# A change to a kernel

A Trainium2 kernel in raw Bass for eight cores. Each change is traced through the code before it is run; then its result is given, and at the end why.

## The inputs

From the reference program:

~~~python
kernel_name = 'mk_seq_postln_d1_jaxref_4096_8fc910'
def setup_inputs(seed: int = 0):
    np.random.seed(seed)
    _w = jnp.asarray
    def _L0_attn_setup():
        import jax, jax.numpy as jnp
        import numpy as np
        import math
        D_MODEL = 2048
        D_STATE = 16
        EXPAND = 2
        D_INNER = D_MODEL * EXPAND
        DT_RANK = math.ceil(D_MODEL / 16)
        BATCH, SEQ_LEN = (2, 512)
        key = jax.random.key(seed)
        ks = jax.random.split(key, 6)
        x = jax.random.normal(ks[0], (BATCH, SEQ_LEN, D_INNER), dtype=jnp.float32)
        A_log = jnp.log(jax.random.uniform(ks[1], (D_INNER, D_STATE), minval=0.5, maxval=16.0, dtype=jnp.float32))
        D = jnp.ones((D_INNER,), dtype=jnp.float32)
        x_proj_w = 0.02 * jax.random.normal(ks[2], (DT_RANK + 2 * D_STATE, D_INNER), dtype=jnp.float32)
        dt_init_std = DT_RANK ** (-0.5)
        dt_proj_w = jax.random.uniform(ks[3], (D_INNER, DT_RANK), minval=-dt_init_std, maxval=dt_init_std, dtype=jnp.float32)
        dt = jnp.exp(jax.random.uniform(ks[4], (D_INNER,), dtype=jnp.float32) * (math.log(0.1) - math.log(0.001)) + math.log(0.001))
        dt = jnp.clip(dt, 0.0001, None)
        dt_proj_b = dt + jnp.log(-jnp.expm1(-dt))
        return {'x': x, 'A_log': A_log, 'D': D, 'x_proj_w': x_proj_w, 'dt_proj_w': dt_proj_w, 'dt_proj_b': dt_proj_b}
    _L0_attn_in = _L0_attn_setup()
    def _L0_ffn_setup():
        import jax, jax.numpy as jnp
        import numpy as np
        QMAX = 127.0
        key = jax.random.key(seed)
        k1, k2 = jax.random.split(key)
        input_act = jax.random.normal(k1, (4, 2048, 4096), dtype=jnp.float32)
        weight = jax.random.normal(k2, (4096, 4096), dtype=jnp.float32) * 0.02
        return {'input_act': input_act, 'weight': weight}
    _L0_ffn_in = _L0_ffn_setup()
    _d = {
        "L0_attn_x": _L0_attn_in["x"],
        "L0_attn_A_log": _L0_attn_in["A_log"],
        "L0_attn_D": _L0_attn_in["D"],
        "L0_attn_x_proj_w": _L0_attn_in["x_proj_w"],
        "L0_attn_dt_proj_w": _L0_attn_in["dt_proj_w"],
        "L0_attn_dt_proj_b": _L0_attn_in["dt_proj_b"],
        "L0_ffn_weight": _L0_ffn_in["weight"],
    }
    _x0 = _d["L0_attn_x"]
    _d["L0_attn_x"] = jax.random.normal(jax.random.fold_in(jax.random.key(seed), 1), (4, 2048, 4096), dtype=_x0.dtype)
    del _x0
    return _d
~~~

## The kernel

This version passes the check below. Parts that the changes do not touch are left out, as marked.

~~~python
from contextlib import ExitStack
import numpy as np
import concourse.bass as bass
import concourse.mybir as mybir
from concourse.bass_utils import run_bass_kernel_spmd
F32 = mybir.dt.float32
BF16 = mybir.dt.bfloat16
F16 = mybir.dt.float16
AF = mybir.ActivationFunctionType
OP = mybir.AluOpType
AX = mybir.AxisListType
MAGIC = 1536.0
EPS = 1e-5
def _build(D, P, L, N, R):
    assert D == 4096 and P == 1024 and L == 1024 and N == 16 and R == 128
    T = P + L
    NT = D // 128
    G = NT * N
    NC8 = L // 128
    XP = R + 2 * N
    NB = D // 128
    NJ = D // 512
    nc = bass.Bass("TRN2", target_bir_lowering=False)
    def dram_in(name, shape, dt=F32):
        return nc.dram_tensor(name, shape, dt, kind="ExternalInput").ap()
    xT = dram_in("xT", [D, T])
    x_own = dram_in("x_own", [L, D])
    alog_in = dram_in("alog", [128, NT * N])
    dvec_in = dram_in("dvec", [128, NT])
    dtb_in = dram_in("dtb", [128, NT])
    xpw_in = dram_in("xpw", [128, NT * XP])
    dtw_in = dram_in("dtw", [R, D])
    W_in = dram_in("W", [D, D])
    identb_in = dram_in("identb", [128, 128], BF16)
# ... lines 35 to 41 stand in the diff
    es = ExitStack()
    with es:
        def sem(name):
# ... lines 45 to 51 stand in the diff
        l_ye = sem("l_ye")
        l_dst = [sem(f"l_dst{k}") for k in range(2)]
        l_W = [sem(f"l_W{k}") for k in range(2)]
        l_dch = [sem(f"l_dch{k}") for k in range(4)]
        l_rst = [sem(f"l_rst{k}") for k in range(4)]
# ... lines 57 to 81 stand in the diff
            return stack.enter_context(nc.psum_tensor(name, [128, cols], dt))
        identb = sb(es, "identb_sb", 128, BF16)
        identh = sb(es, "identh_sb", 128, F16)
        identf = sb(es, "identf_sb", 128)
        eps_sb = sb(es, "eps_sb", 1)
# ... lines 87 to 102 left out
        dtin = sb(esAD, "dtin", T, BF16)
        dtw16 = sb(esAD, "dtw16", D, BF16)
        A_sb = sb(esAD, "A_sb", G)
        dtb = sb(esAD, "dtb_sb", NT)
        dvec = sb(esAD, "dvec_sb", NT)
        esX = ExitStack()
        alog = sb(esX, "alog_sb", G)
        xwf = sb(esX, "xwf", NT * XP)
        xw16 = sb(esX, "xw16", NT * XP, BF16)
        dwf = sb(esX, "dwf", D)
        xld = [sb(esX, f"xld{k}", T) for k in range(4)]
        xb = [sb(esX, f"xb{k}", T, BF16) for k in range(4)]
        ps_dtin = pst(esX, "ps_dtin", T)
        ps_bc = pst(esX, "ps_bc", T)
# ... lines 117 to 147 stand in the diff
        xqT = sb(esF, "xqT", NT * L, BF16)
        slab = [sb(esF, f"slab{k}", NT * 512, BF16) for k in range(2)]
        Wn = [sb(esF, f"Wn{k}", D) for k in range(2)]
        ye = sb(esF, "ye", D, BF16)
        qb = [sb(esF, f"qb{k}", D, F16) for k in range(2)]
# ... lines 153 to 155 left out
        sqj = [sb(esF, f"sqj{k}", 512, BF16) for k in range(2)]
        ps_T = [pst(esF, f"ps_T{k}", 1024, F16) for k in range(2)]
        ps_F = [pst(esF, f"ps_F{k}", 512) for k in range(5)]
        ps_W = pst(esF, "ps_W", 512)
        esF.close()
# ... lines 161 to 174 stand in the diff
            return 2 * b + 1 if b < 4 else b + 8
        def kE(tt, grp):
            return 4 * sE(tt) + grp
        def kW(b, grp):
            return 4 * sW(b) + grp
        blk = es.enter_context(nc.Block())
        @blk.sync
        def _(sp):
# ... lines 183 to 185 left out
            sp.dma_start(out=dvec[:], in_=dvec_in[:]).then_inc(l_small, 16)
            sp.dma_start(out=identb[:], in_=identb_in[:]).then_inc(l_small, 16)
            sp.dma_start(out=identh[:], in_=identh_in[:]).then_inc(l_small, 16)
            sp.dma_start(out=identf[:], in_=identf_in[:]).then_inc(l_small, 16)
            for i in range(NT):
                k = i % 4
                if i >= 4:
                    if i % 2 == 0:
                        sp.wait_ge(v_xc, (i - 4) // 2 + 1)
                    else:
                        sp.wait_ge(a_xc, (i - 4) // 2 + 1)
# ... lines 197 to 234 stand in the diff
                    sp.wait_ge(a_q, tt - 1)
                sp.dma_start(out=xe[tt % 2], in_=x_own[tt * 128 : (tt + 1) * 128, :]).then_inc(l_xe[tt % 2], 16)
            def load_y(tt):
                if tt >= 1:
                    sp.wait_ge(v_z, tt)
                sp.dma_start(out=ye[:], in_=yT_hbm[tt * 128 : (tt + 1) * 128, :]).then_inc(l_ye, 16)
            def load_r(tt):
# ... lines 242 to 249 left out
                sp.dma_start(out=rl[tt % 4][:, 0 : D - 512],
                             in_=r_hbm[tt * 128 : (tt + 1) * 128, 0 : D - 512]).then_inc(l_rl[tt % 4], 16)
            load_x(0)
            sp.wait_ge(l_yst[0], 16 * (NT // 2))
            sp.wait_ge(l_yst[1], 16 * (NT // 2))
# ... lines 255 to 268 left out
        def _(pe):
            pe.wait_ge(v_xw, 1)
            for i in range(NT):
# ... lines 272 to 275 left out
                for c in range(T // 512):
                    pe.matmul(ps_dtin[:, c * 512 : (c + 1) * 512], xw16[:, i * XP : i * XP + R],
                              xb[i % 4][:, c * 512 : (c + 1) * 512], start=(i == 0), stop=(i == NT - 1))
                for c in range(T // 512):
                    mm = pe.matmul(ps_bc[0 : 2 * N, c * 512 : (c + 1) * 512],
                                   xw16[:, i * XP + R : (i + 1) * XP],
# ... lines 282 to 289 stand in the diff
                if i == 0 and c == 0:
                    pe.wait_ge(v_dtin, 1)
                    pe.wait_ge(a_dtin, 1)
                    pe.wait_ge(g_dw, 1)
                if 4 * i + c > 0:
# ... lines 295 to 348 stand in the diff
                if n == 0:
# ... lines 350 to 389 stand in the diff
                        pe.wait_ge(v_ev, k // 2)
                    else:
                        pe.wait_ge(a_ev, k // 2)
            def transpose_q(tt, grp):
# ... lines 394 to 397 left out
                for c in range(8):
                    o = (grp * 8 + c) * 128
                    mm = pe.matmul(ps_T[k % 2][:, c * 128 : (c + 1) * 128], qb[sE(tt) % 2][:, o : o + 128], identh[:],
                                   is_transpose=True, start=True, stop=True)
                mm.then_inc(p_T, 1)
            def transpose_W(b, grp):
# ... lines 404 to 407 left out
                for c in range(8):
                    o = (grp * 8 + c) * 128
                    mm = pe.matmul(ps_T[k % 2][:, c * 128 : (c + 1) * 128], qb[sW(b) % 2][:, o : o + 128], identh[:],
                                   is_transpose=True, start=True, stop=True)
                mm.then_inc(p_T, 1)
            def ffn(jg, tt):
# ... lines 414 to 423 left out
                for kt in range(NT):
                    mm = pe.matmul(ps_F[q % 5][:], xqT[:, kt * L + tt * 128 : kt * L + (tt + 1) * 128],
                                   slab[jg % 2][:, kt * 512 : (kt + 1) * 512], start=(kt == 0), stop=(kt == NT - 1))
                mm.then_inc(p_F, 1)
            def spread_scale(jg):
# ... lines 429 to 431 left out
                for c in range(4):
                    b = 4 * jg + c
                    mm = pe.matmul(ps_W[:, c * 128 : (c + 1) * 128], wsc[:, b : b + 1].to_broadcast([128, 128]),
                                   identf[:], is_transpose=True, start=True, stop=True)
                mm.then_inc(p_w, 1)
# ... lines 437 to 462 left out
        def _(act):
# ... lines 464 to 466 left out
            act.activation(alog[:], alog[:], AF.Exp).then_inc(a_A, 1)
            for i in range(1, NT, 2):
# ... lines 469 to 471 left out
                act.activation(xb[i % 4][:], xld[i % 4][:], AF.Copy).then_inc(a_xc, 1)
            act.wait_ge(p_xproj, NT)
            act.activation(dtin[:, 0:1024], ps_dtin[:, 0:1024], AF.Copy).then_inc(a_dtin, 1)
            def exp_dt(i, c):
                act.wait_ge(p_dtp, 4 * i + c + 1)
                if c % 2 == 0 and 2 * i + c // 2 > 0:
                    act.wait_ge(a_ln, 2 * i + c // 2)
                act.activation(ebuf[:, (c % 2) * 512 : (c % 2 + 1) * 512], ps_dt[:], AF.Exp,
                               bias=dtb[:, i : i + 1]).then_inc(a_exp, 1)
# ... lines 481 to 568 stand in the diff
                    act.wait_ge(p_T, 4 * (sE(tt) - 1))
                act.activation(qb[sE(tt) % 2][:].bitcast(BF16), xe[tt % 2], AF.Square,
                               accum_out=dssq[:, tt : tt + 1]).then_inc(a_ssq, 1)
                act.wait_ge(a_ssq, tt + 1)
                act.activation(dlnv[:, tt : tt + 1], dssq[:, tt : tt + 1], AF.Ln, scale=1.0 / D,
                               bias=eps_sb[:]).then_inc(a_rs, 1)
                act.wait_ge(a_rs, 2 * tt + 1)
                act.activation(drstd[:, tt : tt + 1], dlnv[:, tt : tt + 1], AF.Exp, scale=-0.5).then_inc(a_rs, 1)
            def quant_x(tt):
                act.wait_ge(v_qs, tt + 1)
                act.activation(qb[sE(tt) % 2][:], xe[tt % 2], AF.Copy, scale=dqs[:, tt : tt + 1],
                               bias=MAGIC).then_inc(a_q, 1)
            def quant_W(b):
# ... lines 582 to 584 left out
                act.activation(qb[sW(b) % 2][:], Wn[b % 2][:], AF.Copy, scale=wqs[:, b : b + 1],
                               bias=MAGIC).then_inc(a_wq, 1)
# ... lines 587 to 590 left out
            def evac_q(tt, grp):
                k = kE(tt, grp)
                act.wait_ge(p_T, k + 1)
                dst = bass.AP(xqT, grp * 8 * L + tt * 128, [[NT * L, 128], [L, 8], [1, 128]])
                act.activation(dst, ps_T[k % 2][:].rearrange("p (a b) -> p a b", b=128), AF.Copy,
                               bias=-MAGIC).then_inc(a_ev, 1)
            def evac_W(b, grp):
# ... lines 598 to 602 left out
                dst = bass.AP(slab[(b // 4) % 2], grp * 8 * 512 + (b % 4) * 128, [[NT * 512, 128], [512, 8], [1, 128]])
                act.activation(dst, ps_T[k % 2][:].rearrange("p (a b) -> p a b", b=128), AF.Copy,
                               bias=-MAGIC).then_inc(a_ev, 1)
            def scale_rows(jg):
# ... lines 607 to 609 left out
                act.activation(wscR[jg % 2][:], ps_W[:], AF.Copy).then_inc(a_wr, 1)
            def square_r(q):
                jg, tt = divmod(q, NC8)
# ... lines 613 to 615 left out
                src = rl[tt % 4][:, D - 512 : D] if jg == NJ - 1 else dch[q % 4][:]
                act.activation(sqj[q % 2][:], src, AF.Square, accum_out=rssq[:, q : q + 1]).then_inc(a_sq, 1)
            def final_scale(tt):
                f = tt * 8
                act.wait_ge(v_var, tt + 1)
                act.activation(fst[:, f + 4 : f + 5], fst[:, f + 3 : f + 4], AF.Ln, bias=eps_sb[:]).then_inc(a_fr, 1)
                act.wait_ge(a_fr, 2 * tt + 1)
                act.activation(fst[:, f + 5 : f + 6], fst[:, f + 4 : f + 5], AF.Exp, scale=-0.5).then_inc(a_fr, 1)
# ... lines 624 to 626 left out
            act.wait_ge(g_eps, 1)
# ... lines 628 to 670 left out
        def _(v):
            tiny = [0]
            def step(ins):
                ins.then_inc(v_tiny, 1)
# ... lines 675 to 679 left out
            v.tensor_scalar_mul(A_sb[:], alog[:], -1.0).then_inc(v_A, 1)
# ... lines 681 to 684 left out
                v.tensor_copy(xb[i % 4][:], xld[i % 4][:]).then_inc(v_xc, 1)
            v.wait_ge(p_xproj, NT)
            v.wait_ge(g_dw, 1)
            v.wait_ge(a_A, 1)
# ... lines 689 to 736 stand in the diff
                nc.vector.scalar_tensor_tensor(xe[tt % 2], xe[tt % 2], 1.0, ye[:], OP.mult, OP.add,
                                               accum_out=zsum[:, tt : tt + 1]).then_inc(v_z, 1)
                v.wait_ge(v_z, tt + 1)
                v.tensor_scalar_mul(nmean[:, tt : tt + 1], zsum[:, tt : tt + 1], -1.0 / D).then_inc(v_nm, 1)
            def absmax_d(tt):
                v.wait_ge(g_d, tt + 1)
# ... lines 743 to 747 left out
            def act_scale(tt):
                v.wait_ge(a_rs, 2 * tt + 2)
                nc.vector.scalar_tensor_tensor(asc[:, tt : tt + 1], damax[:, tt : tt + 1], 1.0 / 127.0,
                                               drstd[:, tt : tt + 1], OP.mult, OP.mult).then_inc(v_asc, 1)
# ... lines 752 to 759 left out
            def evac_q(tt, grp):
                k = kE(tt, grp)
                v.wait_ge(p_T, k + 1)
                dst = bass.AP(xqT, grp * 8 * L + tt * 128, [[NT * L, 128], [L, 8], [1, 128]])
                v.tensor_scalar_add(dst, ps_T[k % 2][:].rearrange("p (a b) -> p a b", b=128),
                                    -MAGIC).then_inc(v_ev, 1)
            def evac_W(b, grp):
# ... lines 767 to 771 left out
                dst = bass.AP(slab[(b // 4) % 2], grp * 8 * 512 + (b % 4) * 128, [[NT * 512, 128], [512, 8], [1, 128]])
                v.tensor_scalar_add(dst, ps_T[k % 2][:].rearrange("p (a b) -> p a b", b=128),
                                    -MAGIC).then_inc(v_ev, 1)
            def ffn_out(q):
                jg, tt = divmod(q, NC8)
# ... lines 777 to 781 left out
                nc.vector.scalar_tensor_tensor(o16[q % 2][:], ps_F[q % 5][:], asc[:, tt : tt + 1], wscR[jg % 2][:],
                                               OP.mult, OP.mult).then_inc(v_fo, 1)
                v.wait_ge(l_dch[q % 4], 16 * (q // 4 + 1))
                v.wait_ge(v_fo, q + 1)
                dst = dch[q % 4][:]
                if jg == NJ - 1:
                    dst = rl[tt % 4][:, D - 512 : D]
# ... lines 789 to 794 left out
                nc.vector.scalar_tensor_tensor(dst, dch[q % 4][:], drstd[:, tt : tt + 1], o16[q % 2][:],
                                               OP.mult, OP.add, accum_out=rsum[:, q : q + 1]).then_inc(v_r, 1)
            def final_stats(tt):
# ... lines 798 to 800 left out
                step(v.reduce_sum(fst[:, f : f + 1], bass.AP(rsum, tt, [[NC8 * NJ, 128], [NC8, NJ]]), axis=AX.X))
                step(v.tensor_scalar_mul(fst[:, f : f + 1], fst[:, f : f + 1], 1.0 / D))
                step(v.reduce_sum(fst[:, f + 1 : f + 2], bass.AP(rssq, tt, [[NC8 * NJ, 128], [NC8, NJ]]), axis=AX.X))
                step(v.tensor_tensor(fst[:, f + 2 : f + 3], fst[:, f : f + 1], fst[:, f : f + 1], OP.mult))
                nc.vector.scalar_tensor_tensor(fst[:, f + 3 : f + 4], fst[:, f + 1 : f + 2], 1.0 / D,
                                               fst[:, f + 2 : f + 3], OP.mult, OP.subtract).then_inc(v_var, 1)
            def final_norm(tt):
# ... lines 808 to 810 left out
                v.tensor_scalar(rl[tt % 4], rl[tt % 4], fst[:, f : f + 1], fst[:, f + 5 : f + 6],
                                OP.subtract, OP.mult).then_inc(v_n, 1)
# ... lines 813 to 858 left out
            final_norm(NC8 - 2)
            final_norm(NC8 - 1)
        @blk.gpsimd
        def _(g_):
# ... lines 863 to 904 stand in the diff
                g_.wait_ge(g_d, tt + 1)
                g_.dma_start(out=d_hbm[tt * 128 : (tt + 1) * 128, :], in_=xe[tt % 2]).then_inc(l_dst[tt % 2], 16)
            def load_dch(q):
                jg, tt = divmod(q, NC8)
                if q - 4 >= NC8 * (NJ - 1):
                    g_.wait_ge(v_r, q - 3)
                elif q >= 4:
                    g_.wait_ge(l_rst[q % 4], 16 * (q // 4))
                    g_.wait_ge(a_sq, q - 3)
                g_.wait_ge(l_dst[tt % 2], 16 * (tt // 2 + 1))
                g_.dma_start(out=dch[q % 4][:],
                             in_=bass.AP(d_hbm.tensor, tt * 128 * D + jg * 512, [[D, 128], [1, 512]])
                             ).then_inc(l_dch[q % 4], 16)
            def store_r(q):
                jg, tt = divmod(q, NC8)
                g_.wait_ge(v_r, q + 1)
                g_.dma_start(out=bass.AP(r_hbm.tensor, tt * 128 * D + jg * 512, [[D, 128], [1, 512]]),
# ... lines 922 to 938 left out
def kernel(L0_attn_x, L0_attn_A_log, L0_attn_D, L0_attn_x_proj_w,
# ... lines 940 to 944 left out
    N = A_log.shape[1]
    R = np.asarray(L0_attn_dt_proj_w).shape[1]
    P = Tfull // 2
    L = Tfull // 2
    NT = Dm // 128
    key = (Dm, P, L, N, R)
    if key not in _NC_CACHE:
        _NC_CACHE[key] = _build(Dm, P, L, N, R)
# ... lines 953 to 957 left out
    dvec = by_tile(L0_attn_D)
    dtb = by_tile(L0_attn_dt_proj_b)
    xpw = by_tile(np.asarray(L0_attn_x_proj_w, np.float32).T)
    dtw = np.ascontiguousarray(np.asarray(L0_attn_dt_proj_w, np.float32).T)
    Wm = np.ascontiguousarray(np.asarray(L0_ffn_weight, np.float32))
    identb = np.eye(128, dtype=np.float32).astype(ml_dtypes.bfloat16)
    identh = np.eye(128, dtype=np.float16)
    identf = np.eye(128, dtype=np.float32)
    in_maps = []
    for c in range(8):
        b, h = c // 2, c % 2
        xT = np.zeros((Dm, P + L), np.float32)
        if h == 1:
            xT[:, 0:P] = x[b, 0:P].T
        xT[:, P:] = x[b, h * L : (h + 1) * L].T
        in_maps.append({
            "xT": xT, "x_own": np.ascontiguousarray(x[b, h * L : (h + 1) * L]),
            "alog": alog, "dvec": dvec, "dtb": dtb, "xpw": xpw, "dtw": dtw, "W": Wm,
            "identb": identb, "identh": identh, "identf": identf,
# ... lines 977 to 979 left out
    for c in range(8):
        b, h = c // 2, c % 2
        out[b, h * L : (h + 1) * L] = res.results[c]["out"]
    return out
~~~

## The check

Each version is built for the chip and then run in the instruction-level simulator with its race detector on. The run must end, and the outputs must be finite and agree with the reference within bounds. A version can fail by a data race, a semaphore race, a deadlock, NaN or inf, wrong values, a read of memory that it has not written, or a refusal by the build. The simulator fills memory that was never written with NaN and refuses most reads of bytes that still belong to an earlier tile.

## Change 1, to the kernel above

~~~diff
--- before.py
+++ after.py
@@ -35,7 +35,6 @@
     identh_in = dram_in("identh", [128, 128], F16)
     identf_in = dram_in("identf", [128, 128])
     out_hbm = nc.dram_tensor("out", [L, D], F32, kind="ExternalOutput").ap()
-    c_hbm = nc.dram_tensor("c_st", [N, L], BF16).ap()
     yT_hbm = nc.dram_tensor("yT_st", [L, D], BF16).ap()
     d_hbm = nc.dram_tensor("d_st", [L, D], F32).ap()
     r_hbm = nc.dram_tensor("r_st", [L, D], F32).ap()
@@ -45,7 +44,9 @@
             return es.enter_context(nc.semaphore(name))
         l_small, l_xw, l_dw = sem("l_small"), sem("l_xw"), sem("l_dw")
         l_x = [sem(f"l_x{k}") for k in range(4)]
-        l_cst, l_C = sem("l_cst"), sem("l_C")
+        l_w = [sem(f"l_w{k}") for k in range(5)]
+        l_h = [sem(f"l_h{k}") for k in range(6)]
+        l_u = sem("l_u")
         l_xt = [sem(f"l_xt{k}") for k in range(2)]
         l_yst = [sem(f"l_yst{k}") for k in range(2)]
         l_xe = [sem(f"l_xe{k}") for k in range(2)]
@@ -57,25 +58,24 @@
         l_rl = [sem(f"l_rl{k}") for k in range(4)]
         l_out = [sem(f"l_out{k}") for k in range(4)]
         p_xproj, p_bt = sem("p_xproj"), sem("p_bt")
-        p_dtp, p_tr = sem("p_dtp"), sem("p_tr")
-        p_P, p_O, p_ns = sem("p_P"), sem("p_O"), sem("p_ns")
+        p_dtp, p_c, p_O, p_y = sem("p_dtp"), sem("p_c"), sem("p_O"), sem("p_y")
         p_T, p_F, p_w = sem("p_T"), sem("p_F"), sem("p_w")
         v_xw, v_xc, v_A, v_bc, v_dtin = sem("v_xw"), sem("v_xc"), sem("v_A"), sem("v_bc"), sem("v_dtin")
-        v_BT, v_dg = sem("v_BT"), sem("v_dg")
-        v_R, v_P, v_O = sem("v_R"), sem("v_P"), sem("v_O")
+        v_BT, v_dg, v_dD = sem("v_BT"), sem("v_dg"), sem("v_dD")
+        v_R, v_c, v_O = sem("v_R"), sem("v_c"), sem("v_O")
         v_z, v_nm, v_am, v_qs = sem("v_z"), sem("v_nm"), sem("v_am"), sem("v_qs")
         v_wam, v_wqs, v_ev = sem("v_wam"), sem("v_wqs"), sem("v_ev")
         v_tiny = sem("v_tiny")
         v_asc, v_fo, v_r = sem("v_asc"), sem("v_fo"), sem("v_r")
         v_var, v_n = sem("v_var"), sem("v_n")
         a_A, a_xc, a_dtin = sem("a_A"), sem("a_xc"), sem("a_dtin")
-        a_exp, a_ln, a_dd = sem("a_exp"), sem("a_ln"), sem("a_dd")
-        a_E, a_dA, a_y, a_tr = sem("a_E"), sem("a_dA"), sem("a_y"), sem("a_tr")
+        a_exp, a_ln = sem("a_exp"), sem("a_ln")
+        a_E, a_dA, a_y = sem("a_E"), sem("a_dA"), sem("a_y")
         a_ssq, a_rs, a_q = sem("a_ssq"), sem("a_rs"), sem("a_q")
         a_wr = sem("a_wr")
         a_wq, a_ev, a_sq, a_fr = sem("a_wq"), sem("a_ev"), sem("a_sq"), sem("a_fr")
-        g_dw, g_u, g_x, g_c = sem("g_dw"), sem("g_u"), sem("g_x"), sem("g_c")
-        g_dg, g_d, g_eps = sem("g_dg"), sem("g_d"), sem("g_eps")
+        g_dw, g_up, g_uo, g_x, g_w = sem("g_dw"), sem("g_up"), sem("g_uo"), sem("g_x"), sem("g_w")
+        g_d, g_eps = sem("g_d"), sem("g_eps")
         def sb(stack, name, cols, dt=F32, parts=128):
             return stack.enter_context(nc.sbuf_tensor(name, [parts, cols], dt))
         def pst(stack, name, cols, dt=F32):
@@ -117,31 +117,31 @@
         esX.close()
         esD = ExitStack()
         bcS = sb(esD, "bcS", T, BF16, 32)
-        BT = sb(esD, "BT", 2 * NC8 * 32)
-        diagP = sb(esD, "diagP", N * NC8 * 128, BF16)
-        diagO = sb(esD, "diagO", N * NC8 * 128, BF16)
-        Crep = sb(esD, "Crep", N * L, BF16)
+        BT = sb(esD, "BT", 2 * NC8 * 32, BF16)
+        diagB = sb(esD, "diagB", N * NC8 * 128, BF16)
+        diagC = sb(esD, "diagC", N * NC8 * 128, BF16)
         ones = sb(esD, "ones", P, BF16)
         xt = [sb(esD, f"xt{k}", T) for k in range(2)]
         ebuf = sb(esD, "ebuf", 1024)
-        dts = [sb(esD, f"dts{k}", T) for k in range(2)]
+        dts = [sb(esD, f"dts{k}", T) for k in range(3)]
         tot = [sb(esD, f"tot{k}", 1) for k in range(2)]
-        ubuf = sb(esD, "ubuf", T, BF16)
-        uT = [sb(esD, f"uT{k}", T, BF16) for k in range(2)]
+        up = [sb(esD, f"up{k}", P, BF16) for k in range(2)]
+        uo = sb(esD, "uo", L, BF16)
+        uT = [sb(esD, f"uT{k}", L, BF16) for k in range(2)]
         x16 = [sb(esD, f"x16{k}", L, BF16) for k in range(2)]
         dD = [sb(esD, f"dD{k}", 128, BF16) for k in range(2)]
         Er = [sb(esD, f"Er{k}", P, BF16) for k in range(3)]
+        wr = [sb(esD, f"wr{k}", P, BF16) for k in range(5)]
+        wT = [sb(esD, f"wT{k}", P, BF16) for k in range(5)]
         dAr = [sb(esD, f"dAr{k}", L, BF16) for k in range(3)]
-        hr = [sb(esD, f"hr{k}", L, BF16) for k in range(3)]
-        gr = [sb(esD, f"gr{k}", L, BF16) for k in range(3)]
+        hr = [sb(esD, f"hr{k}", L, BF16) for k in range(6)]
+        hT = [sb(esD, f"hT{k}", L, BF16) for k in range(6)]
         carry = sb(esD, "carry", 2 * N)
-        y16 = sb(esD, "y16", L, BF16)
         yT16 = [sb(esD, f"yT16{k}", L, BF16) for k in range(2)]
-        ps_P = pst(esD, "ps_P", P)
-        ps_O = pst(esD, "ps_O", L)
+        ps_O = [pst(esD, f"ps_O{k}", L) for k in range(2)]
         ps_y = pst(esD, "ps_y", L)
         ps_dt = pst(esD, "ps_dt", 512)
-        ps_tr = pst(esD, "ps_tr", 1024, BF16)
+        ps_c = pst(esD, "ps_c", 512)
         esD.close()
         esAD.close()
         esF = ExitStack()
@@ -161,14 +161,12 @@
         xe = [slab[1][:, k * 2 * D : (k + 1) * 2 * D].bitcast(F32) for k in range(2)]
         rl = [Wn[k][:] for k in range(2)]
         rl += [slab[0][:, k * 2 * D : (k + 1) * 2 * D].bitcast(F32) for k in range(2)]
-        tr_at = {("u", 0, 0): 0, ("u", 0, 1): 1}
-        for i in range(NT):
-            if i >= 1:
-                tr_at[("y", i - 1)] = len(tr_at)
-            if i + 1 < NT:
-                tr_at[("u", i + 1, 0)] = len(tr_at)
-                tr_at[("u", i + 1, 1)] = len(tr_at)
-        tr_at[("y", NT - 1)] = len(tr_at)
+        PL = N + 5
+        y_at, c_at = {}, {}
+        for p in range(PL - 3, G):
+            c_at.setdefault(p - PL + 3 + (p % N == 0), []).append(p)
+        for k in range(G):
+            y_at.setdefault(k - k % N + max(k % N + 3, 5 + (k % N) // 2), []).append(k)
         def sE(tt):
             return 2 * tt if tt < 4 else tt + 4
         def sW(b):
@@ -197,38 +195,53 @@
                 sp.dma_start(out=xld[k][:], in_=xT[i * 128 : (i + 1) * 128, :]).then_inc(l_x[k], 16)
                 if i == 3:
                     sp.dma_start(out=dwf[:], in_=dtw_in[:]).then_inc(l_dw, 16)
-            sp.wait_ge(v_bc, 1)
-            sp.dma_start(out=c_hbm[:], in_=bcS[N : 2 * N, P:T]).then_inc(l_cst, 16)
             sp.wait_ge(p_xproj, NT)
             sp.wait_ge(g_dw, 1)
             for i in range(2):
                 sp.dma_start(out=xt[i][:], in_=xT[i * 128 : (i + 1) * 128, :]).then_inc(l_xt[i], 16)
-            sp.wait_ge(l_cst, 16)
-            for q in range(4):
+            def by_piece(t):
+                return t[:].rearrange("p (c d) -> p c d", d=128)
+            def turn_u(i):
+                sp.wait_ge(g_uo, i + 1)
+                if i >= 2:
+                    sp.wait_ge(p_O, N * (i - 1))
+                sp.dma_start(out=by_piece(uT[i % 2]), in_=uo[:], transpose=True).then_inc(l_u, 16)
+            def turn_w(p):
+                sp.wait_ge(g_w, p + 1)
+                if p >= 5:
+                    sp.wait_ge(p_c, p - 4)
+                sp.dma_start(out=by_piece(wT[p % 5]), in_=wr[p % 5][:], transpose=True).then_inc(l_w[p % 5], 16)
+            def turn_h(g):
+                sp.wait_ge(v_O, g + 1)
+                if g >= 6:
+                    sp.wait_ge(p_y, g - 5)
+                sp.dma_start(out=by_piece(hT[g % 6]), in_=hr[g % 6][:], transpose=True).then_inc(l_h[g % 6], 16)
+            def store_y(i):
+                sp.wait_ge(a_y, i + 1)
                 sp.dma_start(
-                    out=Crep[:, q * 4 * L : (q + 1) * 4 * L],
-                    in_=bass.AP(c_hbm.tensor, q * 4 * L, [[0, 128], [1, 4 * L]]),
-                ).then_inc(l_C, 16)
-            for i in range(NT):
-                if i + 2 < NT:
-                    sp.wait_ge(g_x, i + 1)
-                    sp.dma_start(out=xt[i % 2][:],
-                                 in_=xT[(i + 2) * 128 : (i + 3) * 128, :]).then_inc(l_xt[i % 2], 16)
-                if i >= 1:
-                    sp.wait_ge(a_tr, tr_at[("y", i - 1)] + 1)
-                    sp.dma_start(
-                        out=bass.AP(yT_hbm.tensor, (i - 1) * 128, [[D, 128], [128 * D, NC8], [1, 128]]),
-                        in_=yT16[(i - 1) % 2][:],
-                    ).then_inc(l_yst[(i - 1) % 2], 16)
-            i = NT - 1
-            sp.wait_ge(a_tr, tr_at[("y", i)] + 1)
-            sp.dma_start(
-                out=bass.AP(yT_hbm.tensor, i * 128, [[D, 128], [128 * D, NC8], [1, 128]]),
-                in_=yT16[i % 2][:],
-            ).then_inc(l_yst[i % 2], 16)
-            sp.wait_ge(v_O, G)
-            sp.wait_ge(g_c, G)
-            sp.wait_ge(p_ns, G)
+                    out=bass.AP(yT_hbm.tensor, i * 128, [[D, 128], [128 * D, NC8], [1, 128]]),
+                    in_=yT16[i % 2][:],
+                ).then_inc(l_yst[i % 2], 16)
+            turn_u(0)
+            for p in range(PL):
+                turn_w(p)
+            sp.wait_ge(g_x, 1)
+            sp.dma_start(out=xt[0][:], in_=xT[2 * 128 : 3 * 128, :]).then_inc(l_xt[0], 16)
+            for g in range(G):
+                i, n = divmod(g, N)
+                if g + PL < G:
+                    turn_w(g + PL)
+                turn_h(g)
+                if n == 6 and i >= 1:
+                    store_y(i - 1)
+                if n == 8 and i + 1 < NT:
+                    turn_u(i + 1)
+                if n == 9 and i + 3 < NT:
+                    sp.wait_ge(g_x, i + 2)
+                    sp.dma_start(out=xt[(i + 3) % 2][:],
+                                 in_=xT[(i + 3) * 128 : (i + 4) * 128, :]).then_inc(l_xt[(i + 3) % 2], 16)
+            store_y(NT - 1)
+            sp.wait_ge(a_y, NT)
             def load_x(tt):
                 if tt >= 2:
                     sp.wait_ge(l_dst[tt % 2], 16 * (tt // 2))
@@ -282,8 +295,9 @@
                                    xb[i % 4][:, c * 512 : (c + 1) * 512], start=(i == 0), stop=(i == NT - 1))
                 mm.then_inc(p_xproj, 1)
             pe.wait_ge(v_bc, 1)
+            ps_bt = ps_c[:].bitcast(BF16)
             for c in range(2 * NC8):
-                mm = pe.matmul(ps_tr[:, c * 32 : (c + 1) * 32], bcS[:, c * 128 : (c + 1) * 128],
+                mm = pe.matmul(ps_bt[:, c * 32 : (c + 1) * 32], bcS[:, c * 128 : (c + 1) * 128],
                                identb[0:32, 0:32], is_transpose=True, start=True, stop=True)
             mm.then_inc(p_bt, 1)
             def dt_proj(i, c):
@@ -295,54 +309,30 @@
                     pe.wait_ge(a_exp, 4 * i + c)
                 pe.matmul(ps_dt[:], dtw16[:, i * 128 : (i + 1) * 128], dtin[:, c * 512 : (c + 1) * 512],
                           start=True, stop=True).then_inc(p_dtp, 1)
-            def transpose_u(i, half):
-                at = tr_at[("u", i, half)]
-                if at == 0:
+            def last_state(p):
+                i, n = divmod(p, N)
+                if p == 0:
                     pe.wait_ge(v_BT, 1)
-                else:
-                    pe.wait_ge(a_tr, at)
-                pe.wait_ge(g_u, 2 * i + half + 1)
+                if n == 0 and i >= 1:
+                    pe.wait_ge(v_c, i)
+                pe.wait_ge(l_w[p % 5], 16 * (p // 5 + 1))
+                o = (i % 2) * N + n
                 for c in range(NC8):
-                    mm = pe.matmul(ps_tr[:, c * 128 : (c + 1) * 128],
-                                   ubuf[:, half * P + c * 128 : half * P + (c + 1) * 128], identb[:],
-                                   is_transpose=True, start=True, stop=True)
-                mm.then_inc(p_tr, 1)
-            def transpose_y(i):
-                pe.wait_ge(a_tr, tr_at[("y", i)])
-                pe.wait_ge(a_y, i + 1)
-                for c in range(NC8):
-                    mm = pe.matmul(ps_tr[:, c * 128 : (c + 1) * 128], y16[:, c * 128 : (c + 1) * 128],
-                                   identb[:], is_transpose=True, start=True, stop=True)
-                mm.then_inc(p_tr, 1)
-            def dbx_prefix(g):
+                    mm = pe.matmul(ps_c[:, o : o + 1], wT[p % 5][:, c * 128 : (c + 1) * 128],
+                                   BT[:, c * 32 + n : c * 32 + n + 1], start=(c == 0), stop=(c == NC8 - 1))
+                mm.then_inc(p_c, 1)
+            def scan_input(g):
                 i, n = divmod(g, N)
                 if n == 0:
-                    pe.wait_ge(a_tr, tr_at[("u", i, 0)] + 1)
+                    pe.wait_ge(l_u, 16 * (i + 1))
                 if i == 0:
-                    pe.wait_ge(v_dg, n + 1)
-                if g >= 1:
-                    pe.wait_ge(v_P, g)
+                    pe.wait_ge(v_dg, 2 * n + 1)
+                if g >= 2:
+                    pe.wait_ge(v_O, g - 1)
                 for c in range(NC8):
                     o = (n * NC8 + c) * 128
-                    mm = pe.matmul(ps_P[:, c * 128 : (c + 1) * 128], uT[i % 2][:, c * 128 : (c + 1) * 128],
-                                   diagP[:, o : o + 128], start=True, stop=True)
-                mm.then_inc(p_P, 1)
-            def dbx_own(g):
-                i, n = divmod(g, N)
-                if n == 0:
-                    pe.wait_ge(a_tr, tr_at[("u", i, 1)] + 1)
-                if i == 0:
-                    if n < 8:
-                        pe.wait_ge(v_dg, N + n + 1)
-                    else:
-                        pe.wait_ge(g_dg, n - 7)
-                if g >= 1:
-                    pe.wait_ge(v_O, g)
-                for c in range(NC8):
-                    o = (n * NC8 + c) * 128
-                    mm = pe.matmul(ps_O[:, c * 128 : (c + 1) * 128],
-                                   uT[i % 2][:, P + c * 128 : P + (c + 1) * 128],
-                                   diagO[:, o : o + 128], start=True, stop=True)
+                    mm = pe.matmul(ps_O[g % 2][:, c * 128 : (c + 1) * 128], uT[i % 2][:, c * 128 : (c + 1) * 128],
+                                   diagB[:, o : o + 128], start=True, stop=True)
                 mm.then_inc(p_O, 1)
             def sum_states(g):
                 i, n = divmod(g, N)
@@ -350,40 +340,37 @@
                     if i >= 1:
                         pe.wait_ge(a_y, i)
                     pe.wait_ge(g_x, i + 1)
-                    pe.wait_ge(a_dd, i + 1)
-                    for c in range(L // 512):
-                        pe.matmul(ps_y[:, c * 512 : (c + 1) * 512], dD[i % 2][:],
-                                  x16[i % 2][:, c * 512 : (c + 1) * 512], start=True, stop=False)
-                pe.wait_ge(g_c, g + 1)
-                for c in range(L // 512):
-                    mm = pe.matmul(ps_y[:, c * 512 : (c + 1) * 512], identb[:],
-                                   gr[g % 3][:, c * 512 : (c + 1) * 512], start=False, stop=(n == N - 1))
-                mm.then_inc(p_ns, 1)
+                    pe.wait_ge(v_dD, i + 1)
+                    for c in range(NC8):
+                        pe.matmul(ps_y[:, c * 128 : (c + 1) * 128], x16[i % 2][:, c * 128 : (c + 1) * 128],
+                                  dD[i % 2][:], start=(c % 4 == 0), stop=False)
+                if i == 0:
+                    pe.wait_ge(v_dg, 2 * n + 2)
+                pe.wait_ge(l_h[g % 6], 16 * (g // 6 + 1))
+                for c in range(NC8):
+                    o = (n * NC8 + c) * 128
+                    mm = pe.matmul(ps_y[:, c * 128 : (c + 1) * 128], diagC[:, o : o + 128],
+                                   hT[g % 6][:, c * 128 : (c + 1) * 128], start=False,
+                                   stop=(n == N - 1 and c % 4 == 3))
+                mm.then_inc(p_y, 1)
             for c in range(4):
                 dt_proj(0, c)
-            transpose_u(0, 0)
-            transpose_u(0, 1)
-            dbx_prefix(0)
-            for g in range(G):
+            for c in range(4):
+                dt_proj(1, c)
+            for p in range(PL - 3):
+                last_state(p)
+            scan_input(0)
+            for g in range(G + 3):
                 i, n = divmod(g, N)
                 if g + 1 < G:
-                    dbx_prefix(g + 1)
-                dbx_own(g)
-                if g >= 2:
-                    sum_states(g - 2)
-                if i + 1 < NT:
-                    if n in (1, 3, 5, 7):
-                        dt_proj(i + 1, n // 2)
-                    if n == 9:
-                        transpose_u(i + 1, 0)
-                    if n == 12:
-                        transpose_u(i + 1, 1)
-                if n == 6 and i >= 1:
-                    transpose_y(i - 1)
-            sum_states(G - 2)
-            sum_states(G - 1)
-            transpose_y(NT - 1)
-            pe.wait_ge(a_tr, len(tr_at))
+                    scan_input(g + 1)
+                for p in c_at.get(g, []):
+                    last_state(p)
+                for k in y_at.get(g, []):
+                    sum_states(k)
+                if i + 2 < NT and n in (0, 1, 4, 5):
+                    dt_proj(i + 2, (0, 1, 4, 5).index(n))
+            pe.wait_ge(a_y, NT)
             def free_T(k):
                 if k >= 2:
                     if k % 2 == 0:
@@ -481,88 +468,72 @@
             def ln_dt(i, half):
                 act.wait_ge(a_exp, 4 * i + 2 * half + 2)
                 if half == 0:
-                    act.activation(dts[i % 2][:, 0:P], ebuf[:], AF.Ln, bias=1.0,
+                    if i >= 2:
+                        act.wait_ge(v_R, i - 1)
+                    if i >= 3:
+                        act.wait_ge(a_E, N * (i - 2))
+                    act.activation(dts[i % 3][:, 0:P], ebuf[:], AF.Ln, bias=1.0,
                                    accum_out=tot[i % 2][:]).then_inc(a_ln, 1)
                 else:
-                    act.activation(dts[i % 2][:, P:T], ebuf[:], AF.Ln, bias=1.0).then_inc(a_ln, 1)
-            def diag_D(i):
-                if i >= 2:
-                    act.wait_ge(p_ns, N * (i - 2) + 1)
-                act.activation(dD[i % 2][:], identb[:], AF.Copy, scale=dvec[:, i : i + 1]).then_inc(a_dd, 1)
-            def evac_u(i, half):
-                act.wait_ge(p_tr, tr_at[("u", i, half)] + 1)
-                if i >= 2:
-                    if half == 0:
-                        act.wait_ge(p_P, N * (i - 1))
-                    else:
-                        act.wait_ge(p_O, N * (i - 1))
-                act.activation(uT[i % 2][:, half * P : (half + 1) * P], ps_tr[:], AF.Copy).then_inc(a_tr, 1)
-            def evac_y(i):
-                act.wait_ge(p_ns, N * (i + 1))
-                if i >= 1:
-                    act.wait_ge(p_tr, tr_at[("y", i - 1)] + 1)
-                act.activation(y16[:], ps_y[:], AF.Copy).then_inc(a_y, 1)
-            def evac_yT(i):
-                act.wait_ge(p_tr, tr_at[("y", i)] + 1)
-                if i >= 2:
-                    act.wait_ge(l_yst[i % 2], 16 * (i // 2))
-                act.activation(yT16[i % 2][:], ps_tr[:], AF.Copy).then_inc(a_tr, 1)
-            def decay_prefix(g):
-                i, n = divmod(g, N)
+                    if i >= 3:
+                        act.wait_ge(a_dA, N * (i - 2))
+                        act.wait_ge(g_uo, i - 2)
+                    act.activation(dts[i % 3][:, P:T], ebuf[:], AF.Ln, bias=1.0).then_inc(a_ln, 1)
+            def prepare(i):
+                exp_dt(i, 0)
+                exp_dt(i, 1)
+                ln_dt(i, 0)
+                exp_dt(i, 2)
+                exp_dt(i, 3)
+                ln_dt(i, 1)
+            def decay_prefix(p):
+                i, n = divmod(p, N)
                 if n == 0:
                     act.wait_ge(v_R, i + 1)
-                if g >= 3:
-                    act.wait_ge(v_P, g - 2)
-                act.activation(Er[g % 3][:], dts[i % 2][:, 0:P], AF.Exp,
-                               scale=A_sb[:, g : g + 1]).then_inc(a_E, 1)
+                if p >= 3:
+                    act.wait_ge(g_w, p - 2)
+                act.activation(Er[p % 3][:], dts[i % 3][:, 0:P], AF.Exp,
+                               scale=A_sb[:, p : p + 1]).then_inc(a_E, 1)
             def decay_own(g):
                 i, n = divmod(g, N)
                 if n == 0:
                     act.wait_ge(a_ln, 2 * i + 2)
                 if g >= 3:
                     act.wait_ge(v_O, g - 2)
-                act.activation(dAr[g % 3][:], dts[i % 2][:, P:T], AF.Exp,
+                act.activation(dAr[g % 3][:], dts[i % 3][:, P:T], AF.Exp,
                                scale=A_sb[:, g : g + 1]).then_inc(a_dA, 1)
+            def evac_y(i):
+                act.wait_ge(p_y, N * (i + 1))
+                if i >= 2:
+                    act.wait_ge(l_yst[i % 2], 16 * (i // 2))
+                act.activation(yT16[i % 2][:], ps_y[:], AF.Copy).then_inc(a_y, 1)
             act.wait_ge(v_dtin, 1)
             act.wait_ge(g_dw, 1)
             act.wait_ge(v_A, 1)
-            exp_dt(0, 0)
-            exp_dt(0, 1)
-            ln_dt(0, 0)
-            exp_dt(0, 2)
-            exp_dt(0, 3)
-            ln_dt(0, 1)
-            diag_D(0)
-            evac_u(0, 0)
-            evac_u(0, 1)
-            decay_prefix(0)
-            decay_prefix(1)
+            prepare(0)
+            for p in range(5):
+                decay_prefix(p)
+            prepare(1)
+            for p in range(5, PL):
+                decay_prefix(p)
             decay_own(0)
+            decay_own(1)
             for g in range(G):
                 i, n = divmod(g, N)
                 if g + 2 < G:
-                    decay_prefix(g + 2)
-                if g + 1 < G:
-                    decay_own(g + 1)
-                if i >= 1 and n == 2:
+                    decay_own(g + 2)
+                if g + PL < G:
+                    decay_prefix(g + PL)
+                if i >= 1 and n == 4:
                     evac_y(i - 1)
-                if i >= 1 and n == 7:
-                    evac_yT(i - 1)
-                if i + 1 < NT:
-                    if n in (2, 4, 6, 8):
-                        exp_dt(i + 1, n // 2 - 1)
-                    if n == 4:
-                        ln_dt(i + 1, 0)
-                    if n == 8:
-                        ln_dt(i + 1, 1)
-                    if n == 10:
-                        evac_u(i + 1, 0)
-                    if n == 11:
-                        diag_D(i + 1)
-                    if n == 13:
-                        evac_u(i + 1, 1)
+                if i + 2 < NT:
+                    if n in (1, 2, 5, 6):
+                        exp_dt(i + 2, (1, 2, 5, 6).index(n))
+                    if n == 3:
+                        ln_dt(i + 2, 0)
+                    if n == 7:
+                        ln_dt(i + 2, 1)
             evac_y(NT - 1)
-            evac_yT(NT - 1)
             def row_scale(tt):
                 act.wait_ge(g_d, tt + 1)
                 if sE(tt) >= 2:
@@ -689,48 +660,58 @@
             v.tensor_copy(bcS[:], ps_bc[0:32, :]).then_inc(v_bc, 1)
             v.tensor_copy(dtin[:, 1024:T], ps_dtin[:, 1024:T]).then_inc(v_dtin, 1)
             v.wait_ge(p_bt, 1)
-            v.tensor_copy(BT[:], ps_tr[:, 0:512]).then_inc(v_BT, 1)
-            v.wait_ge(v_BT, 1)
             v.memset(ones[:], 1.0)
-            for n in range(N):
-                for c in range(NC8):
-                    o = (n * NC8 + c) * 128
-                    ins = v.tensor_scalar_mul(diagP[:, o : o + 128], identb[:], BT[:, c * 32 + n : c * 32 + n + 1])
-                ins.then_inc(v_dg, 1)
-            for n in range(8):
-                for c in range(NC8):
-                    o = (n * NC8 + c) * 128
-                    k = (NC8 + c) * 32 + n
-                    ins = v.tensor_scalar_mul(diagO[:, o : o + 128], identb[:], BT[:, k : k + 1])
-                ins.then_inc(v_dg, 1)
+            v.tensor_copy(BT[:], ps_c[:].bitcast(BF16)[:, 0:512]).then_inc(v_BT, 1)
             def reverse_sum(i):
                 v.wait_ge(a_ln, 2 * i + 1)
-                v.wait_ge(g_u, 2 * i + 1)
-                nc.vector.tensor_tensor_scan(dts[i % 2][:, 0:P], ones[:], dts[i % 2][:, 0:P], tot[i % 2][:],
+                v.wait_ge(g_up, i + 1)
+                nc.vector.tensor_tensor_scan(dts[i % 3][:, 0:P], ones[:], dts[i % 3][:, 0:P], tot[i % 2][:],
                                              OP.mult, OP.subtract).then_inc(v_R, 1)
-            def last_state(g):
-                v.wait_ge(a_E, g + 1)
-                v.wait_ge(p_P, g + 1)
-                nc.vector.scalar_tensor_tensor(Er[g % 3][:], Er[g % 3][:], 1.0, ps_P[:], OP.mult, OP.mult,
-                                               accum_out=carry[:, g % 32 : g % 32 + 1]).then_inc(v_P, 1)
+            def diagonals(n):
+                eye = bass.AP(identb, 0, [[128, 128], [0, NC8], [1, 128]])
+                for k, dst in ((n, diagB), (N + n, diagC)):
+                    col = bass.AP(BT, NC8 * 32 + k, [[2 * NC8 * 32, 128], [32, NC8], [0, 128]])
+                    v.tensor_tensor(dst[:, n * L : (n + 1) * L].rearrange("p (c t) -> p c t", t=128), eye, col,
+                                    OP.mult).then_inc(v_dg, 1)
+            def diag_D(i):
+                if i >= 2:
+                    v.wait_ge(p_y, N * (i - 2) + 1)
+                v.tensor_scalar_mul(dD[i % 2][:], identb[:], dvec[:, i : i + 1]).then_inc(v_dD, 1)
+            def take_carry(i):
+                v.wait_ge(p_c, N * (i + 1))
+                if i >= 2:
+                    v.wait_ge(v_O, N * (i - 1))
+                o = (i % 2) * N
+                v.tensor_copy(carry[:, o : o + N], ps_c[:, o : o + N]).then_inc(v_c, 1)
             def scan(g):
+                i, n = divmod(g, N)
                 v.wait_ge(a_dA, g + 1)
                 v.wait_ge(p_O, g + 1)
-                if g >= 3:
-                    v.wait_ge(g_c, g - 2)
-                v.wait_ge(v_P, g + 1)
-                nc.vector.tensor_tensor_scan(hr[g % 3][:], dAr[g % 3][:], ps_O[:], carry[:, g % 32 : g % 32 + 1],
+                if g >= 6:
+                    v.wait_ge(l_h[g % 6], 16 * (g // 6))
+                if n == 0:
+                    v.wait_ge(v_c, i + 1)
+                o = g % (2 * N)
+                nc.vector.tensor_tensor_scan(hr[g % 6][:], dAr[g % 3][:], ps_O[g % 2][:], carry[:, o : o + 1],
                                              OP.mult, OP.add).then_inc(v_O, 1)
-            v.wait_ge(v_dg, N + 8)
+            v.wait_ge(v_BT, 1)
             reverse_sum(0)
-            last_state(0)
+            for n in range(12):
+                diagonals(n)
+            reverse_sum(1)
+            for n in range(12, N):
+                diagonals(n)
+            diag_D(0)
+            take_carry(0)
             for g in range(G):
                 i, n = divmod(g, N)
-                if g + 1 < G:
-                    last_state(g + 1)
                 scan(g)
-                if n == 8 and i + 1 < NT:
-                    reverse_sum(i + 1)
+                if n == 8 and i + 2 < NT:
+                    reverse_sum(i + 2)
+                if n == 10 and i + 1 < NT:
+                    diag_D(i + 1)
+                if n == 13 and i + 1 < NT:
+                    take_carry(i + 1)
             def add_y(tt):
                 v.wait_ge(l_xe[tt % 2], 16 * (tt // 2 + 1))
                 v.wait_ge(l_ye, 16 * (tt + 1))
@@ -863,42 +844,47 @@
             g_.memset(eps_sb[:], EPS).then_inc(g_eps, 1)
             g_.wait_ge(l_dw, 16)
             g_.tensor_copy(dtw16[:], dwf[:]).then_inc(g_dw, 1)
-            def make_u(i, half):
-                g_.wait_ge(a_ln, 2 * i + half + 1)
-                if half == 0:
-                    g_.wait_ge(l_xt[i % 2], 16 * (i // 2 + 1))
+            def prefix_u(i):
+                g_.wait_ge(a_ln, 2 * i + 1)
+                g_.wait_ge(l_xt[i % 2], 16 * (i // 2 + 1))
+                if i >= 2:
+                    g_.wait_ge(g_w, N * (i - 1))
+                g_.tensor_tensor(up[i % 2][:], dts[i % 3][:, 0:P], xt[i % 2][:, 0:P], OP.mult).then_inc(g_up, 1)
+            def own_u(i):
+                g_.wait_ge(a_ln, 2 * i + 2)
                 if i >= 1:
-                    g_.wait_ge(p_tr, tr_at[("u", i - 1, half)] + 1)
-                g_.tensor_tensor(ubuf[:, half * P : (half + 1) * P], dts[i % 2][:, half * P : (half + 1) * P],
-                                 xt[i % 2][:, half * P : (half + 1) * P], OP.mult).then_inc(g_u, 1)
+                    g_.wait_ge(l_u, 16 * i)
+                g_.tensor_tensor(uo[:], dts[i % 3][:, P:T], xt[i % 2][:, P:T], OP.mult).then_inc(g_uo, 1)
             def cast_x(i):
                 if i >= 2:
-                    g_.wait_ge(p_ns, N * (i - 2) + 1)
+                    g_.wait_ge(p_y, N * (i - 2) + 1)
                 g_.tensor_copy(x16[i % 2][:], xt[i % 2][:, P:T]).then_inc(g_x, 1)
-            make_u(0, 0)
-            make_u(0, 1)
+            def weigh(p):
+                i, n = divmod(p, N)
+                g_.wait_ge(a_E, p + 1)
+                if n == 0:
+                    g_.wait_ge(g_up, i + 1)
+                if p >= 5:
+                    g_.wait_ge(l_w[p % 5], 16 * (p // 5))
+                g_.tensor_tensor(wr[p % 5][:], Er[p % 3][:], up[i % 2][:], OP.mult).then_inc(g_w, 1)
+            prefix_u(0)
+            own_u(0)
+            for p in range(5):
+                weigh(p)
+            prefix_u(1)
             cast_x(0)
-            g_.wait_ge(v_BT, 1)
-            for n in range(8, N):
-                for c in range(NC8):
-                    o = (n * NC8 + c) * 128
-                    k = (NC8 + c) * 32 + n
-                    ins = g_.tensor_scalar(diagO[:, o : o + 128], identb[:], BT[:, k : k + 1], 1.0, OP.mult, OP.mult)
-                ins.then_inc(g_dg, 1)
-            g_.wait_ge(l_C, 64)
+            for p in range(5, PL):
+                weigh(p)
             for g in range(G):
                 i, n = divmod(g, N)
-                g_.wait_ge(v_O, g + 1)
-                if g >= 3:
-                    g_.wait_ge(p_ns, g - 2)
-                g_.tensor_tensor(gr[g % 3][:], hr[g % 3][:], Crep[:, n * L : (n + 1) * L], OP.mult).then_inc(g_c, 1)
-                if i + 1 < NT:
-                    if n == 5:
-                        make_u(i + 1, 0)
-                    if n == 9:
-                        make_u(i + 1, 1)
-                    if n == 10:
-                        cast_x(i + 1)
+                if g + PL < G:
+                    weigh(g + PL)
+                if n == 4 and i + 2 < NT:
+                    prefix_u(i + 2)
+                if n == 6 and i + 1 < NT:
+                    own_u(i + 1)
+                if n == 7 and i + 1 < NT:
+                    cast_x(i + 1)
             def centre(tt):
                 g_.wait_ge(v_nm, tt + 1)
                 g_.tensor_scalar(xe[tt % 2], xe[tt % 2], 1.0, nmean[:, tt : tt + 1], OP.mult, OP.add).then_inc(g_d, 1)
~~~

### Trace

1. Hunks in order.
- DRAM and semaphores: `c_hbm` goes; `l_w[5]`, `l_h[6]`, `l_u`, `p_c`, `p_y`, `v_c`, `v_dD`, `g_up`, `g_uo`, `g_w` come in.
- Buffers: `BT` becomes BF16; `diagB`, `diagC`, three `dts`, `up`, `uo`, `wr`/`wT` (5), `hr`/`hT` (6); PSUM `ps_O[2]`, `ps_y`, `ps_dt`, `ps_c`.
- Schedule tables: `PL = 21`, `c_at`, `y_at`.
- Sync: DMA transposes `turn_u`, `turn_w`, `turn_h`; `store_y`; `xt` reloads.
- PE: B transpose into `ps_c` viewed as BF16; `last_state`, `scan_input`, a new `sum_states`.
- ACT: `ln_dt` waits, `decay_prefix` into `Er`, `evac_y` from `ps_y` straight to `yT16`.
- Vector: `BT` copy, `diagonals`, `diag_D`, `take_carry`, `scan`.
- GpSimd: `prefix_u`, `own_u`, `weigh`, `cast_x`.

2. Space. PSUM banks: `ps_O` 2+2, `ps_y` 2, `ps_dt` 1, `ps_c` 1, total 8, which fits. SBUF in KiB per partition, old `esD`: bcS 4, BT 2, diagonals 64, Crep 32, ones 2, xt 16, ebuf 4, dts 16, ubuf 4, uT 8, x16 4, dD 0.5, Er/dAr/hr/gr 24, y16 2, yT16 4, about 186.5. New: 4+1+64+2+16+4, dts 24, up 4, uo 2, uT 4, x16 4, dD 0.5, Er 6, wr 10, wT 10, dAr 6, hr 12, hT 12, yT16 4, about 189.5. With the printed `esAD` tiles (4+8+2) that is about 204.5 against roughly 208. The remaining allocations stand in the left-out lines 87 to 102, so the byte total cannot be formed.

3. Legality. The transposes are BF16, go to SBUF, span 128 partitions and all issue from `sp`, one stream. `BT[:, c*32+n : c*32+n+1]` is a BF16 moving operand beside BF16 `wT`. `scan` and `take_carry` take one PSUM input each. GpSimd operands `Er`, `up`, `dts`, `xt` are SBUF.

4. Layouts. `wT` piece c is [token, channel]; `last_state` contracts tokens against column n of `BT`, giving [channel, 1], the carry. `scan_input` uses `uT` as lhsT and `diagB` as rhs, giving [channel, token], which the scan runs along. `hT` piece c is [token, channel]. `matmul(ps_y, diagC, hT)` gives `C[t] * hT[t, d]`, [token, channel]. `matmul(ps_y, x16, dD)` contracts channels and gives [token, channel] too. `store_y` writes partition as token with step `D`. `diagonals` reads column `NC8*32 + k` with k = n for B and N+n for C, the own half. All agree.

5. Accumulation in `ps_y`. `start=(c % 4 == 0)` falls on c = 0 and 4, the first matmul of each bank. Columns of c = 1..3 then find cleared bits and overwrite, the idiom for disjoint columns that the Trainium skill page "PSUM — Partial Sum Buffer" gives. In `ps_c` each `last_state` group of eight ends before the next begins, and a start clears bits, not data, so earlier columns keep their sums.

6. Tables. `c_at` keys are `p - 18 + (p % 16 == 0)`: p=18 at step 0, p=31 at step 13, step 14 empty, p=32 and 33 at step 15. p=32 waits `v_c >= 2`, given by `take_carry(1)` after `scan(13)`, which waits `p_c >= 32` from step 13. No cycle there. `y_at`: k=0,1 at step 5, k=4 at 7, k=15 at 18; k=511 at 514, inside `range(G + 3)`.

7. Does the prologue advance? `prepare(1)` needs `dt_proj(1, ·)`, issued ahead of `last_state`. ACT does `decay_prefix(0..4)` (3 and 4 need `weigh(0)`, `weigh(1)`), then `prepare(1)`. `weigh(5)` needs `turn_w(0)` only. `turn_w(5)` needs `p_c >= 1`, reached after PE's `dt_proj(1,3)`. `decay_prefix(16)` needs `reverse_sum(1)`, which needs `prefix_u(1)`, issued before `weigh(5)`. `turn_w(20)` needs `p_c >= 16`, inside the prologue's p = 0..17. Everything is reachable.

8. The bank of `ps_c`. It is 512 fp32 columns, one bank. PE's prologue is `for p in range(PL - 3): last_state(p)`, p = 0..17. For p=16: `if n == 0 and i >= 1: pe.wait_ge(v_c, i)` waits for `take_carry(0)`, which waits `p_c >= 16`. So the read of columns 0..15 lies between p=15 and p=16, and p=17 onward follows in PE's in-order queue. For tile 1: the read follows p=31 and precedes p=32 by the same pair. The first write waits `v_BT >= 1`. The collision suspicion closes on `pe.wait_ge(v_c, i)`.

9. Steady state, PE step g: `scan_input(g+1)` waits `v_O >= g`. `last_state(g+18)` needs `turn_w(g+18)`, issued at sync step g-3, which needs `p_c >= g+14` and `weigh(g+18)`. `turn_h(g)` needs `p_y >= g-5`, that is `sum_states(g-6)` at PE step g-3 or, for k=16, step 21 against `turn_h(22)`. `sum_states(16)` waits `a_y >= 1`; `evac_y(0)` sits at ACT step 20 after `decay_own(22)`, needing `v_O >= 20`, and `decay_prefix(41)`, needing `weigh(38)`. `scan(19)` needs `scan_input(19)` at PE step 18. `scan(22)` waits on `l_h[4]` for `turn_h(16)` only. `scan_input(16)` at step 15 needs `turn_u(1)` from sync step 8, after `own_u(1)` at GpSimd step 6. No cycle.

10. Ring reuse. `wr`: `l_w >= 16*(p//5)`. `wT`: `p_c >= p-4`. `hr`: `l_h >= 16*(g//6)`. `Er`: `g_w >= p-2`. `ps_O[g%2]`: `v_O >= g-1`. `uo`: `l_u >= 16*i`, which also keeps one `turn_u` in flight. Each closes.

11. `xt` reloads. `xt[0]` takes tile 2 after `g_x >= 1`. Readers of tile 0 are `prefix_u(0)`, `own_u(0)`, `cast_x(0)`, all on GpSimd; only the last increments `g_x`. Are the earlier two covered? For tile 0, sync has already waited `g_uo >= 1` in `turn_u(0)` and `g_w` counts beyond `weigh(0)`, which waited `g_up >= 1`. In the loop, `turn_u(i+1)` at n=8 waits `g_uo >= i+2` before the n=9 load. `prefix_u(i+2)` waits `l_xt >= 16*((i+2)//2+1)`: tile 3 loads at step 9 and is read at step 20. Covered.

12. `dts[i%3]` overwrite. `ln_dt(3,0)` waits `v_R >= 2`, `a_E >= 16`; half 1 waits `a_dA >= 16`, `g_uo >= 1`. `ebuf` reuse keeps `a_ln`. `tot[i%2]` is guarded by `v_R >= i-1`. Closed.

13. `ones`. Removed are `v.wait_ge(v_dg, N + 8)` and the old place of the memset. Now `v.memset(ones[:], 1.0)` carries no increment; the next instruction, the `BT` copy, increments `v_BT`, and `v.wait_ge(v_BT, 1)` precedes `reverse_sum(0)`. The VectorE queue is strict FIFO by the PSUM page, and the page "VectorE: DVE Perf Modes" reports that an intervening op removes the stale read. The memset comes after `p_bt`, hence after `p_xproj`, `g_dw`, `a_A`, which frees the aliased `esX` bytes. `weigh` first writes `wr` after `a_E`, and `wT`, `uT` follow from those.

14. Tail. `g_c`, `p_ns` and `v_O >= G` waits go; sync now waits `a_y >= NT`, implying `p_y = G` and so every scan and `turn_h`. All `turn_w` precede `take_carry(31)`. Reads of `dvec` on Vector rest on an `l_small` wait in left-out lines.

15. No certain fault appears. The riskiest new access is VectorE's read of `ps_c` beside PE's writes into that bank, closed by `pe.wait_ge(v_c, i)` and `v.wait_ge(p_c, N * (i + 1))`. Open risks, all only possible: SBUF space near the limit, builder constraints on the SBUF-source transpose, and BF16 rounding of `wr`. The forecast is a pass.

Verdict before the run: it passes the check (chance of passing: 60 in 100).

### Result

The version passed the check. It also gave the right result on a Trainium2 chip.

## Why change 1 passed

A near version failed with a data race:

~~~text
PsumBankConflict: PSUM bank conflict (core 0): PE WRITE(ps_c) and the earlier DVE READ(ps_c) both use PSUM bank 7, partitions 0-31, and nothing orders them: the earlier instruction is DVE instruction #58 and engine PE is only synchronized with DVE instructions through #48.
Prior Instruction I-25546 : DVE TensorCopy out=[dt.float32@carry_set:[[32, 128], [1, 16]]] in=[dt.float32@ps_c_set:[[512, 128], [1, 16]]]  update:S[v_c]++1
Current Instruction I-3937 :  PE Matmult out=[dt.float32@ps_c_set+16:[[512, 128], [1, 1]]] in=[dt.bfloat16@BT_set:[[512, 128], [1, 1]], dt.bfloat16@wT1_set:[[1024, 128], [1, 128]]] start_tensor_calc=True stop_tensor_calc=False tile_size=(128, 128) tile_position=(0, 0) 
~~~

From that version to this one:

~~~diff
--- before.py
+++ after.py
@@ -163,5 +163,7 @@
         rl += [slab[0][:, k * 2 * D : (k + 1) * 2 * D].bitcast(F32) for k in range(2)]
         PL = N + 5
-        y_at = {}
+        y_at, c_at = {}, {}
+        for p in range(PL - 3, G):
+            c_at.setdefault(p - PL + 3 + (p % N == 0), []).append(p)
         for k in range(G):
             y_at.setdefault(k - k % N + max(k % N + 3, 5 + (k % N) // 2), []).append(k)
@@ -312,6 +314,6 @@
                 if p == 0:
                     pe.wait_ge(v_BT, 1)
-                if n == 0 and i >= 2:
-                    pe.wait_ge(v_c, i - 1)
+                if n == 0 and i >= 1:
+                    pe.wait_ge(v_c, i)
                 pe.wait_ge(l_w[p % 5], 16 * (p // 5 + 1))
                 o = (i % 2) * N + n
@@ -349,5 +351,6 @@
                     o = (n * NC8 + c) * 128
                     mm = pe.matmul(ps_y[:, c * 128 : (c + 1) * 128], diagC[:, o : o + 128],
-                                   hT[g % 6][:, c * 128 : (c + 1) * 128], start=False, stop=(n == N - 1))
+                                   hT[g % 6][:, c * 128 : (c + 1) * 128], start=False,
+                                   stop=(n == N - 1 and c % 4 == 3))
                 mm.then_inc(p_y, 1)
             for c in range(4):
@@ -362,6 +365,6 @@
                 if g + 1 < G:
                     scan_input(g + 1)
-                if g + PL - 3 < G:
-                    last_state(g + PL - 3)
+                for p in c_at.get(g, []):
+                    last_state(p)
                 for k in y_at.get(g, []):
                     sum_states(k)
@@ -708,5 +711,5 @@
                 if n == 10 and i + 1 < NT:
                     diag_D(i + 1)
-                if n == 15 and i + 1 < NT:
+                if n == 13 and i + 1 < NT:
                     take_carry(i + 1)
             def add_y(tt):
~~~

The most fragile place is `ps_c`: 512 fp32 columns, one PSUM bank, written by PE in `last_state` and read by VectorE in `take_carry`. The rule comes from the Trainium skill page "PSUM — Partial Sum Buffer": two engines must be kept apart per bank × quadrant, even on disjoint columns. The message enforces the same rule.

The near version waited `if n == 0 and i >= 2: pe.wait_ge(v_c, i - 1)`. That guards only the reuse of the same 16 columns. At p = 16 (i = 1, n = 0) no such wait ran. The message fits that trip: the output is `ps_c_set+16` and the weights are `wT1` (16 % 5 = 1). The earlier copy of 16 columns into `carry` at offset 0 is `take_carry(0)`.

This version has `if n == 0 and i >= 1: pe.wait_ge(v_c, i)`. With `v.wait_ge(p_c, N * (i + 1))` on the other side, each read falls between the last write of one tile and the first write of the next. Matmuls run in program order, so the later writes are covered too.

`take_carry` moves to `n == 13` and `c_at` delays p = 32 from step 14 to step 15. These likely only shorten PE's stall; the new wait without them was not run. The near version's behaviour on a chip is not shown.

The trace in hindsight. Step 8 decided it, naming `pe.wait_ge(v_c, i)`, the line the near version lacked.

False steps:
- Step 2, "(4+8+2) that is about 204.5": 189.5 + 14 = 203.5.
- Step 7, "`weigh(5)` needs `turn_w(0)` only": it also waits `a_E >= 6`, reached after `prepare(1)`. No cycle results.
- Step 9, "at PE step g-3 or, for k=16, step 21": k=17 runs at step 21 and k=18 at step 22, also later than k+3.
- Step 8, "The first write waits `v_BT >= 1`": that holds for the first write of `last_state`. The first writes into `ps_c` are the B transposes through `ps_bt`, which wait `v_bc >= 1`. The ordering still holds.
- Step 13, "`wT`, `uT` follow from those": `uT` does not follow from `weigh` or `a_E`. `turn_u(0)` waits `g_uo >= 1` from `own_u(0)`, which waits `a_ln` and stands before every `weigh`.

Step 2's space total and step 14's `dvec` read rested on left-out lines. The build settles SBUF space and the SBUF-source transposes. The simulator and chip results settle the BF16 rounding of `wr` for these inputs.

To carry over. When one PSUM bank is split into column halves that PE writes and VectorE reads in turn, check that PE's first write into the other half waits on the semaphore of the latest read, not only on the read of the same columns. Run the first trip with i = 1, where a guard such as `i >= 2` skips the wait.
